# A change to a kernel

A Trainium2 kernel in raw Bass. Each change is traced through the code before it is run; then its result is given, and at the end why.

## The inputs

From the reference program:

~~~python
kernel_name = 'mk_seq_postln_d2_jaxref_r8_17c5dd'
~~~

The reference program's inputs, by name, type and shape:

~~~text
L0_attn_x: float32 [4, 512, 128]
L0_attn_Wq: float32 [128, 128]
L0_attn_bq: float32 [128]
L0_attn_Wk: float32 [128, 32]
L0_attn_bk: float32 [32]
L0_attn_Wv: float32 [128, 32]
L0_attn_bv: float32 [32]
L0_attn_ln_g: float32 [128]
L0_attn_ln_b: float32 [128]
L0_attn_Wo: float32 [128, 128]
L0_attn_bo: float32 [128]
L0_ffn_gate_w: float32 [8, 128]
L0_ffn_w1: float32 [8, 128, 704]
L0_ffn_w2: float32 [8, 704, 128]
L0_ffn_w3: float32 [8, 128, 704]
L1_attn_Wq: float32 [128, 64]
L1_attn_Wk: float32 [128, 64]
L1_attn_Wv: float32 [128, 128]
L1_ffn_W1: float32 [128, 512]
L1_ffn_b1: float32 [512]
L1_ffn_quantum_phases: float32 [512]
L1_ffn_quantum_weights_real: float32 [512]
L1_ffn_quantum_weights_imag: float32 [512]
L1_ffn_W2: float32 [512, 128]
L1_ffn_b2: float32 [128]
~~~

## The kernel

This version passes the check below. Parts that the changes do not touch are left out, as marked.

~~~python
from contextlib import ExitStack
import numpy as np
import concourse.bass as bass
from concourse import mybir
FP32 = mybir.dt.float32
FP32R = mybir.dt.float32r
BF16 = mybir.dt.bfloat16
I32 = mybir.dt.int32
ALU = mybir.AluOpType
ACT = mybir.ActivationFunctionType
AX = mybir.AxisListType
P = 128
B, S, D = 4, 512, 128
NT = S // P
H, G, HD = 4, 4, 8
NH = H * G
KV = H * HD
PARTS = 3
TERMS = PARTS * PARTS
ROWS = 96
E, FF0 = 4, 704
FULL = FF0 // P
TAIL = FF0 - FULL * P
NM = E * FF0 // P
DQ = 64
FF1 = 512
NF = FF1 // P
# ... lines 28 to 31 left out
TWO_PI = 2.0 * np.pi
PI_C1 = 6.28125
PI_C2 = float(np.float32(TWO_PI - PI_C1))
TURN = float(np.nextafter(np.float32(TWO_PI), np.float32(0)))
ROUND = 1.5 * 2.0 ** 23
RSQRT_SEED = float(0x5F3759DF)
MAX_GROUPS = [(qt, h0, hn) for qt, hn in ((0, 4), (1, 2), (2, 1), (3, 1)) for h0 in range(0, NH, hn)]
UNITS = [[(0, h, 0, 0), (3, h, 512, 384), (1, h, 640, 128)] for h in range(H)]
# ... lines 40 to 46 stand in the diff
W_TURNS = 10
N_FRONT = 39
N_BACK = 63
# ... lines 50 to 58 stand in the diff
    pairs = [(dst[:, 0:E * FULL, :].rearrange("p (e n) c -> p e (n c)", e=E), src[:, :, 0:FULL * P])]
    for m in range(E // 2):
        pairs.append((dst[:, E * FULL + m, :].rearrange("p (e c) -> p e c", e=2),
                      src[:, 2 * m:2 * m + 2, FULL * P:FF0]))
    return pairs
class Chain:
# ... lines 65 to 68 left out
    def mark(self, ins):
        self.n += 1
        ins.then_inc(self.sem, 1)
    def wait(self):
        self.eng.wait_ge(self.sem, self.base + self.n)
    def link(self, ins):
        self.mark(ins)
        self.wait()
    def end(self):
        assert self.n == self.per, (self.n, self.per)
def build(nc, x, Wq0, bq0, Wk0, bk0, Wv0, bv0, ln_g, ln_b, Wo0, bo0, gate_w, w1, w2, w3,
          Wq1, Wk1, Wv1, fW1, fb1, theta, w_real, w_imag, fW2, fb2, out):
    ctx = ExitStack()
    with ctx:
        def sb(name, shape, dt=FP32):
            return ctx.enter_context(nc.sbuf_tensor(name, shape, dt))
        def sem(name):
            return ctx.enter_context(nc.semaphore(name))
        ident = sb("ident", [P, P])
        ident_h = sb("ident_h", [P, P], BF16)
        future_h = sb("future_h", [P, 4, P], BF16)
        before = sb("before", [P, E, E])
# ... lines 91 to 96 left out
        theta_c, w_real_c, w_imag_c, fb1_c = (vecs[:, NF * n:NF * (n + 1)] for n in range(4))
# ... lines 98 to 112 left out
        th = sb("th", [P, 8, NF])
# ... lines 114 to 123 left out
        negmax = sb("negmax", [P, NT, NH])
        mrow = sb("mrow", [NH, S])
        mparts = sb("mparts", [NH, PARTS, S], BF16)
        hidT = sb("hidT", [P, NM, S])
        flat = hidT[:].rearrange("p a b -> p (a b)")
        probs = flat[:, 0:2 * NU * 1024].rearrange("p (a u n) -> p a u n", a=2, u=NU)
        stage = flat[:, 0:2 * E * FF0].rearrange("p (w e n) -> p w e n", w=2, e=E)
        uT = sb("uT", [P, G, S])
        rden0 = sb("rden0", [P, NT, NH])
        att = sb("att", [P, NT, D])
        attn = xT[:].rearrange("p (t d) -> p t d", t=NT)
        res1 = att
        x1 = sb("x1", [P, NT, D])
        x1T = sb("x1T", [P, S])
        x1_hi = sb("x1_hi", [P, S], FP32R)
        x1_lo = sb("x1_lo", [P, S], FP32R)
        lg = sb("lg", [P, NT, E])
        lgx = sb("lgx", [P, 4, NT, E])
        cmp4 = sb("cmp4", [P, 2, NT, E, E])
        lgs = sb("lgs", [P, NT])
        cw = sb("cw", [P, NT, E])
# ... lines 145 to 159 stand in the diff
        x3_hi, x3_lo = q1, k1a
        nmax1 = sb("nmax1", [P, 2, NT])
        den1 = sb("den1", [P, 2, NT])
        x3 = sb("x3", [P, NT, D])
        actT = uT
        y = sb("y", [P, NT, D])
# ... lines 166 to 169 left out
        ps = ctx.enter_context(nc.psum_tensor("ps", [P, 8, 512], FP32))
        q_scr = nc.dram_tensor("q_scr", (PARTS, HD, NH, S), BF16, kind="Internal").ap()
        k_scr = nc.dram_tensor("k_scr", (PARTS, HD, H, S), BF16, kind="Internal").ap()
# ... lines 173 to 195 left out
        pe_up = sem("pe_up")
# ... lines 197 to 199 left out
        act_x1T = sem("act_x1T")
# ... lines 201 to 203 left out
        dve_part = sem("dve_part")
        act_part = sem("act_part")
        dve_qk = sem("dve_qk")
        dve_max = sem("dve_max")
        dve_mrow = sem("dve_mrow")
# ... lines 209 to 213 left out
        dve_x1lo = sem("dve_x1lo")
        dve_lg = sem("dve_lg")
        dve_cw = sem("dve_cw")
        dve_hid = sem("dve_hid")
# ... lines 218 to 230 left out
        act_sin = sem("act_sin")
        act_relu = sem("act_relu")
        pool_x3 = sem("pool_x3")
        dve_y2 = sem("dve_y2")
        dve_x2 = sem("dve_x2")
        dve_x2T = sem("dve_x2T")
        dve_v1 = sem("dve_v1")
# ... lines 238 to 245 left out
        dve_act = sem("dve_act")
        dve_y = sem("dve_y")
        ch1 = sem("ch1")
        NG = len(MAX_GROUPS)
# ... lines 250 to 257 left out
        def first(b):
            return isinstance(b, int) and b == 0
        @block.sync
        def _(sp):
# ... lines 262 to 268 left out
            def restack(b):
# ... lines 270 to 274 left out
                for a in range(PARTS):
                    rows = slice(PARTS * HD * a, PARTS * HD * (a + 1))
                    sp.dma_start(qstack[rows], q_scr[a].rearrange("d h n -> d (h n)").unsqueeze(0)
                                 .to_broadcast([PARTS, HD, NH * S])).then_inc(qk_in, 16)
                sp.dma_start(kstack[0:TERMS * HD], k_scr.rearrange("c d h n -> (c d) (h n)").unsqueeze(0)
                             .to_broadcast([PARTS, PARTS * HD, H * S])).then_inc(qk_in, 16)
            def restack_max(b):
                sp.wait_ge(dve_mrow, 2 * b + 2)
                for a in range(PARTS):
                    sp.dma_start(qstack[ROWS + a:ROWS + a + 1], mparts[:, a, :]).then_inc(m_in, 16)
            def store(b):
                sp.wait_ge(dve_y, 1 * b + 1)
# ... lines 287 to 309 left out
            sp.dma_start(stage[:, 0], w1[0:E].rearrange("e d n -> d e n")).then_inc(w_up_in, 16)
            sp.dma_start(stage[:, 1], w3[0:E].rearrange("e d n -> d e n")).then_inc(w_up_in, 16)
# ... lines 312 to 333 left out
            sp.wait_ge(y_out, 16 * B + 1)
        @block.gpsimd
        def _(pool):
# ... lines 337 to 350 left out
            gp.affine_select(out=before[:], in_=before[:], compare_op=ALU.is_gt, fill=0.0, base=0,
                             pattern=[[1, E], [-1, E]], channel_multiplier=0).then_inc(w_pool, 1)
            gp.memset(vext[:, :, :, HD:HD + 1], 1.0).then_inc(w_pool, 1)
            pool.wait_ge(w_pool, 4)
            gp.tensor_copy(ident_h[:], ident[:]).then_inc(w_pool, 1)
            gp.memset(y[:, 0, 0:1], 0.0).then_inc(y_out, 1)
            def residual_x(b):
                pool.wait_ge(pe_proj, 4 * b + 1)
                gp.tensor_tensor(xres[:], xin[:], bo_r[:].unsqueeze(1).to_broadcast([P, NT, D]),
                                 ALU.add).then_inc(x_res, 1)
# ... lines 361 to 376 left out
            def residual_x3(b):
                pool.wait_ge(pe_x3, 1 * b + 1)
                gp.tensor_tensor(x3[:], x3[:], b2_r[:].unsqueeze(1).to_broadcast([P, NT, D]),
                                 ALU.add).then_inc(pool_x3, 1)
            pool.wait_ge(w_in, 16 * N_SMALL)
            residual_x(0)
            for n, (hi, lo) in enumerate(zip(up_hi, up_lo)):
                for k, (dst, src) in enumerate(tiles_of(lo, stage[:, n])):
                    pool.wait_ge(w_hi, 3 * n + k + 1)
                    gp.tensor_tensor(dst, src, tiles_of(hi, stage[:, n])[k][0].bitcast(FP32),
                                     ALU.subtract).then_inc(w_lo, 1)
            pool.wait_ge(w_hi, 7)
            gp.tensor_tensor(f1_lo[:], f1[:], f1_hi[:].bitcast(FP32), ALU.subtract).then_inc(w_lo, 1)
# ... lines 390 to 399 left out
        def _(act):
            sc = nc.scalar
            def xT_out(b):
# ... lines 403 to 405 left out
                sc.activation(xT[:], ps[:, 4, :], ACT.Copy).then_inc(act_xT, 1)
            def part(b, which, a):
                dst, src, bias, rows = ((qparts, ps[:, 7, :], bq_c, P),
                                        (kparts, ps[0:KV, 4, :], bk_c[0:KV], KV))[which]
                if a == 0:
                    act.wait_ge(pe_proj, 4 * b + 2 + which)
                    if which == 0 and not first(b):
                        act.wait_ge(qk_out, 16 * 2 * PARTS * b)
                    sc.activation(dst[:, a, :], src, ACT.Identity, bias=bias).then_inc(act_part, 1)
                else:
                    act.wait_ge(dve_part, 3 * b + 1 + which)
                    sc.activation(dst[:, a, :], part_f[0:rows, :], ACT.Copy).then_inc(act_part, 1)
            def exps(b, n):
# ... lines 419 to 422 left out
                if g < 2:
                    if u == 0 and not first(b):
# ... lines 425 to 428 left out
                sc.activation(probs[:, g % 2, u, :].rearrange("p (a n) -> p a n", a=2),
                              ps[:, pair:pair + 2, :], ACT.Exp, scale=SCALE0).then_inc(act_exp, 1)
            def zT_out(b):
                act.wait_ge(pe_tail, 4 * b + 1)
                sc.activation(zT[:], ps[:, 7, :], ACT.Identity, bias=lnb_c,
                              scale=lng_c).then_inc(act_zT, 1)
            def x1T_out(b):
# ... lines 436 to 444 stand in the diff
            def silus(b, m):
                act.wait_ge(pe_up, 2 * NM * b + 2 * m + 1)
                if not (first(b) and m < 2):
                    act.wait_ge(dve_hid, NM * b + m - 1)
                sc.activation(silu[:, m % 2, :], ps[:, 2 * (m % 2), :], ACT.Silu).then_inc(act_silu, 1)
            def qk1_out(b):
                act.wait_ge(pe_x2, 4 * b + 2)
                sc.activation(q1[:], ps[:, 6, :], ACT.Copy).then_inc(act_qk1, 1)
                act.wait_ge(pe_x2, 4 * b + 3)
                sc.activation(k1a[:], ps[:, 5, :], ACT.Copy).then_inc(act_qk1, 1)
            def exp1(b, n):
# ... lines 456 to 460 left out
                for t in range(t0, t0 + nt):
                    w = (t + 1) * P
                    last = sc.activation(prob1[n][:, col:col + w], ps[:, 5 + n % 2, col:col + w], ACT.Exp,
                                         bias=nmax1[:, 1, t:t + 1], scale=SCALE1,
                                         accum_out=den1[:, 0, t:t + 1])
                    col += w
                last.then_inc(act_p1, 1)
            def x3_out(b):
                act.wait_ge(pe_x3, 1 * b + 1)
# ... lines 470 to 483 stand in the diff
            xT_out(0)
            act.wait_ge(w_dve, 1)
            for which in range(2):
                for a in range(2):
                    part(0, which, a)
            act.wait_ge(w_up_in, 32)
            for n, hi in enumerate(up_hi):
                for dst, src in tiles_of(hi, stage[:, n]):
                    sc.activation(dst, src, ACT.Copy).then_inc(w_hi, 1)
            sc.activation(f1_hi[:], f1[:], ACT.Copy).then_inc(w_hi, 1)
            act.wait_ge(w_dve, W_TURNS)
            sc.activation(th[:, 4:6, :], th[:, 2:4, :], ACT.Sin, scale=TURN).then_inc(w_act, 1)
            def element(b, more, back):
                prev = b - 1
                for n in range(NQ):
                    exps(b, n)
                    if back and n == X1[1]:
                        qk1_out(prev)
                    for k in range(NB1):
                        if back and A1[k] == n:
                            exp1(prev, k)
# ... lines 505 to 532 stand in the diff
            element(B - 1, False, True)
            last = B - 1
            qk1_out(last)
            for n in range(NB1):
                exp1(last, n)
            x3_out(last)
            hidden1_out(last, 0)
            hidden1_out(last, 1)
            for f in range(NF):
                sines(last, f)
                rectify(last, f)
                if f + 2 < NF:
# ... lines 545 to 551 stand in the diff
                mm(dst, hi, vlo, start=False, stop=False)
                return mm(dst, lo, vhi, start=False, stop=True)
            def cols(t):
                return slice(t * P, (t + 1) * P)
            def project(b):
                pe.wait_ge(x_in, 16 * b + 16)
                if not first(b):
                    pe.wait_ge(dve_lg, 2 * b - 1)
                for t in range(NT):
                    last = tr(ps[:, 4, cols(t)], xin[:, t, :], ident[:])
                last.then_inc(pe_proj, 1)
            def project_qk(b):
                pe.wait_ge(act_xT, 1 * b + 1)
                mm(ps[:, 7, :], wq0[:], xT[:], start=True, stop=True).then_inc(pe_proj, 1)
                mm(ps[0:KV, 4, :], wk0[:], xT[:], start=True, stop=True).then_inc(pe_proj, 1)
            def project_v(b):
                pe.wait_ge(dve_part, 3 * b + 1)
                for t in range(NT):
                    last = mm(ps[:, 7, KV * t:KV * (t + 1)], xT[:, cols(t)], wv0[:], start=True, stop=True)
# ... lines 571 to 586 stand in the diff
                       start=True, stop=False)
                    last = mm(dst[:, qt * P:n], ident_h[:], future_h[:, 0, :], start=False, stop=True)
                last.then_inc(pe_max, 1)
# ... lines 590 to 604 stand in the diff
                    n_q = S - q0
                    last = mm(ps[:, pair + col // 512, col % 512:col % 512 + n_q], kstack[:, h, cols(kb)],
                              qstack[:, H * g + h, q0:S], start=True, stop=True)
                last.then_inc(pe_unit, 1)
            def values(b, g, k):
                bank = (7, 4)[g % 2]
                if k == 0:
# ... lines 612 to 620 stand in the diff
                for kb in ((0,), (1, 3), (2,))[k]:
                    for h in range(H):
                        u, col, q0 = PLACE[kb, h]
                        last = mm(ps[32 * h:32 * h + 32, bank, q0:S], vext[:, kb, h, :],
                                  probs[:, g % 2, u, col:col + S - q0], start=(kb == 0), stop=(kb == 2))
                if k == 2:
                    last.then_inc(pe_av, 1)
            def transpose_o(b, t):
# ... lines 629 to 632 left out
                for g in range(G):
                    last = tr(ps[:, (7, 4)[t % 2], cols(g)], uT[:, g, cols(t)], ident[:])
                last.then_inc(pe_o, 1)
            def transpose_z(b):
                pe.wait_ge(dve_z, 1 * b + 1)
                for t in range(NT):
                    last = tr(ps[:, 7, cols(t)], attn[:, t, :], ident[:])
                last.then_inc(pe_tail, 1)
            def project_out(b):
                pe.wait_ge(act_zT, 1 * b + 1)
                for t in range(NT):
                    last = mm(ps[:, 4, cols(t)], zT[:, cols(t)], wo0[:], start=True, stop=True)
                last.then_inc(pe_tail, 1)
            def transpose_x1(b):
                pe.wait_ge(dve_x1, 1 * b + 1)
                for t in range(NT):
# ... lines 649 to 655 stand in the diff
            def experts_up(b, m):
                pair = 2 * (m % 2)
                if m == 0:
                    pe.wait_ge(dve_x1lo, 1 * b + 1)
                    pe.wait_ge(act_exp, NQ * (b + 1))
                if m >= 2:
                    pe.wait_ge(dve_hid, NM * b + m - 1)
                for n in range(2):
                    split3(ps[:, pair + n, :], up_hi[n][:, m, :], up_lo[n][:, m, :],
                           x1_hi[:], x1_lo[:]).then_inc(pe_up, 1)
# ... lines 666 to 677 stand in the diff
                    last.then_inc(pe_down, 1)
            def project1(b, k):
                if k == 0:
                    pe.wait_ge(dve_x2, 1 * b + 1)
                    for t in range(NT):
                        last = tr(ps[:, 5, cols(t)], x2[:, t, :], ident[:])
                    last.then_inc(pe_x2, 1)
                elif k == 1:
                    pe.wait_ge(dve_x2T, 1 * b + 1)
                    mm(ps[:, 6, :], wq1[:].rearrange("p a d -> p (a d)"), x2T[:], start=True, stop=True).then_inc(pe_x2, 1)
                    mm(ps[:, 5, :], wk1[:].rearrange("p a d -> p (a d)"), x2T[:], start=True, stop=True).then_inc(pe_x2, 1)
                else:
                    pe.wait_ge(dve_q1, 1 * b + 1)
                    for t in range(NT):
                        last = mm(ps[:, 6, cols(t)], x2T[:, cols(t)], wv1[:], start=True, stop=True)
                    last.then_inc(pe_x2, 1)
            def scores1(b, n):
# ... lines 695 to 697 left out
                elif n == 1:
                    pe.wait_ge(dve_v1, 1 * b + 1)
# ... lines 700 to 726 left out
            def transpose_x3(b):
                pe.wait_ge(dve_x3, 1 * b + 1)
                for t in range(NT):
                    last = tr(ps[:, 6, cols(t)], x3[:, t, :], ident[:])
                last.then_inc(pe_x3, 1)
            def hidden1(b, f):
                if f == 0:
                    pe.wait_ge(dve_x3lo, 1 * b + 1)
                if f >= 2:
                    pe.wait_ge(act_h1, NF * b + f - 1)
                split3(ps[:, 5 + f % 2, :], f1_hi[:, cols(f)], f1_lo[:, cols(f)],
                       x3_hi[:], x3_lo[:]).then_inc(pe_h1, 1)
            def output1(b, f):
                if f == 0:
                    pe.wait_ge(act_h1, NF * b + 3)
                pe.wait_ge(act_relu, NF * b + f + 1)
                for t in range(NT):
                    last = mm(ps[:, 5, cols(t)], actT[:, f, cols(t)], f2[:, f, :], start=(f == 0 and t == 0),
                              stop=(f == NF - 1), skip_group_check=True)
                if f == NF - 1:
                    last.then_inc(pe_y, 1)
            pe.wait_ge(w_pool, Z_CONST)
            pe.wait_ge(w_in, 16 * N_SMALL)
            tr(ps[:, 5, 0:N_VEC], vec_rows[:], ident[0:N_VEC, 0:N_VEC]).then_inc(w_pe, 1)
# ... lines 751 to 753 left out
            def element(b, more, back):
                prev = b - 1
                chunk = 0
                for j in range(NG):
                    scores_for_max(b, j)
                    if back and j in DOWN_AT:
                        experts_down(prev, chunk // E, chunk % E)
                        chunk += 1
                transpose_max(b)
                while back and chunk < NT * E:
                    experts_down(prev, chunk // E, chunk % E)
                    chunk += 1
                for n in range(NQ):
# ... lines 767 to 769 left out
                    for step, at in ((project1, X1), (scores1, S1), (transpose_p1, T1), (values1, V1)):
                        for k in range(len(at)):
                            if back and at[k] == n:
                                step(prev, k)
                for k in range(3):
# ... lines 775 to 791 stand in the diff
                    experts_up(b, m)
# ... lines 793 to 807 stand in the diff
            element(0, True, False)
            with pe.Fori(1, B - 1) as b:
# ... lines 810 to 827 stand in the diff
            front = Chain(dve, ch0, N_FRONT)
            back = Chain(dve, ch1, N_BACK)
            def per_tile(ap):
                return ap.unsqueeze(2).to_broadcast([P, NT, D])
            def layer_norm(chain, n, src, dst, done, stages=range(LN_STAGES)):
                s = ln_s[n]
                for k in stages:
# ... lines 835 to 840 left out
                    elif k == 1:
# ... lines 842 to 850 left out
                    elif k < LN_STAGES - 1:
                        if k % 3 == 1:
                            ins = ve.tensor_tensor(s[:, 2, :], s[:, 1, :], s[:, 1, :], ALU.mult)
                        elif k % 3 == 2:
                            ins = ve.scalar_tensor_tensor(s[:, 3, :], s[:, 2, :], -0.5, s[:, 0, :],
                                                          ALU.mult, ALU.mult)
                        else:
                            ins = ve.scalar_tensor_tensor(s[:, 1, :], s[:, 3, :], 1.5, s[:, 1, :],
# ... lines 859 to 865 left out
            def part_rest(b, which, a):
                dst, src, bias, rows = ((qparts, ps[:, 7, :], bq_c, P),
                                        (kparts, ps[0:KV, 4, :], bk_c[0:KV], KV))[which]
                work = part_f[0:rows, :]
                dve.wait_ge(act_part, 4 * b + 2 * which + a)
                if a == 1:
                    if which:
                        dve.wait_ge(dve_qk, 2 * b + 1)
                    ve.scalar_tensor_tensor(work, src, bias, dst[:, 0, :], ALU.add,
                                            ALU.subtract).then_inc(dve_part, 1)
                else:
                    ve.tensor_tensor(dst[:, 2, :], work, dst[:, 1, :], ALU.subtract).then_inc(dve_qk, 1)
            def values_in(b):
                dve.wait_ge(pe_proj, 4 * b + 4)
                if not first(b):
                    dve.wait_ge(pe_av, G * b)
                ve.tensor_tensor(vext[:, :, :, 0:HD],
                                 ps[:, 7, 0:NT * KV].rearrange("p (t h d) -> p t h d", t=NT, h=H),
                                 bv_r[:].rearrange("p (a h d) -> p a h d", a=1, h=H).to_broadcast([P, NT, H, HD]),
                                 ALU.add).then_inc(dve_part, 1)
            def maxima(b, j):
                qt, h0, hn = MAX_GROUPS[j]
                n = (qt + 1) * P
                dve.wait_ge(pe_max, NG * b + j + 1)
# ... lines 890 to 903 stand in the diff
            def uT_out(b, g):
                dve.wait_ge(pe_av, G * b + g + 1)
                ve.tensor_copy(uT[:, g, :], ps[:, (7, 4)[g % 2], :]).then_inc(dve_uT, 1)
            def divide(b, t):
                dve.wait_ge(pe_o, NT * b + t + 1)
                if t == 0 and not first(b):
                    dve.wait_ge(dve_z, 1 * b)
                heads = ps[:, (7, 4)[t % 2], :].rearrange("p (h c) -> p h c", c=32)
                front.link(ve.reciprocal(rden0[:, t, :], heads[:, :, HD]))
                ve.tensor_tensor(att[:, t, :].rearrange("p (h c) -> p h c", c=HD), heads[:, :, 0:HD],
                                 rden0[:, t, :].unsqueeze(2).to_broadcast([P, NH, HD]),
                                 ALU.mult).then_inc(dve_o, 1)
            def norm_z(b, k):
                if k == 0:
                    dve.wait_ge(dve_o, NT * (b + 1))
                    if not first(b):
                        dve.wait_ge(pe_tail, 4 * b)
                layer_norm(front, 0, att, attn, dve_z, (k,))
            def norm_x1(b, k):
                if k == 0:
                    dve.wait_ge(pe_tail, 4 * b + 2)
                    dve.wait_ge(x_res, 1 * b + 1)
                    ve.tensor_tensor(res1[:].rearrange("p t d -> p (t d)"), ps[:, 4, :],
                                     xres[:].rearrange("p t d -> p (t d)"), ALU.add).then_inc(dve_wo, 1)
                    dve.wait_ge(dve_wo, 1 * b + 1)
                    if not first(b):
# ... lines 930 to 939 stand in the diff
                if k == 0:
                    dve.wait_ge(pe_tail, 4 * b + 4)
                    ve.tensor_copy(lg[:].rearrange("p t e -> p (t e)"), ps[:, 4, 0:NT * E]).then_inc(dve_lg, 1)
                elif k == 1:
                    dve.wait_ge(dve_lg, 2 * b + 1)
                    ve.tensor_tensor(cmp4[:, 0], other, own, ALU.is_gt)
                    front.mark(ve.tensor_tensor(cmp4[:, 1], other, own, ALU.is_equal))
                else:
                    front.wait()
                if k == 2:
                    front.mark(ve.tensor_tensor(cmp4[:, 1].rearrange("p t e j -> p t (e j)"),
                                                cmp4[:, 1].rearrange("p t e j -> p t (e j)"),
                                                before[:].rearrange("p e j -> p (e j)").unsqueeze(1)
                                                .to_broadcast([P, NT, E * E]), ALU.mult))
# ... lines 954 to 963 left out
                elif k == 8:
                    ve.tensor_tensor(lgx[:, 2], lg[:], lgs[:].unsqueeze(2).to_broadcast([P, NT, E]),
                                     ALU.subtract).then_inc(dve_lg, 1)
            def gate_weights(b):
                dve.wait_ge(act_gate, 1 * b + 1)
                ve.scalar_tensor_tensor(cw[:], lgx[:, 3], 1.0, lgx[:, 0], ALU.add, ALU.mult).then_inc(dve_cw, 1)
            def expert_hidden(b, m):
                dve.wait_ge(act_silu, NM * b + m + 1)
                dve.wait_ge(pe_up, 2 * NM * b + 2 * m + 2)
                if m == 0:
                    dve.wait_ge(pe_av, G * (b + 1))
                ve.tensor_tensor(hidT[:, m, :], silu[:, m % 2, :], ps[:, 2 * (m % 2) + 1, :],
                                 ALU.mult).then_inc(dve_hid, 1)
            def mix(b, t):
                if t == 0:
                    back.begin(b)
                    dve.wait_ge(dve_cw, 1 * b + 1)
# ... lines 981 to 987 stand in the diff
                        back.link(ins)
                ins.then_inc(dve_y2, 1)
            def norm_x2(b):
                dve.wait_ge(dve_y2, NT * (b + 1))
                layer_norm(back, 1, res, x2, dve_x2)
            def x2T_out(b):
                dve.wait_ge(pe_x2, 4 * b + 1)
# ... lines 995 to 1001 stand in the diff
                                 ALU.subtract).then_inc(dve_q1, 1)
                dve.wait_ge(act_qk1, 2 * b + 2)
                ve.tensor_copy(k1b[64:P, :], ps[64:P, 5, :])
                back.link(ve.tensor_tensor(k1b[0:64, :], ps[0:64, 5, :], k1a[0:64, :].bitcast(FP32),
                                           ALU.subtract))
                ve.tensor_tensor(k1a[64:P, :], ps[64:P, 5, :], k1a[64:P, :].bitcast(FP32),
                                 ALU.subtract).then_inc(dve_k1, 1)
            def maximum1(b, n):
# ... lines 1010 to 1018 left out
                ve.tensor_scalar(nmax1[:, 1, t0:t0 + nt], nmax1[:, 0, t0:t0 + nt], SCALE1, None,
                                 ALU.mult).then_inc(dve_m1, 1)
            def probs_out1(b, n):
# ... lines 1022 to 1026 left out
                ve.tensor_copy(probT1[n][:, 0:w], ps[:, 5 + n % 2, 0:w]).then_inc(dve_pT, 1)
            def attend1(b, n):
                t0, nt = GROUPS1[n]
                dve.wait_ge(act_p1, NB1 * b + n + 1)
                back.link(ve.reciprocal(den1[:, 1, t0:t0 + nt], den1[:, 0, t0:t0 + nt]))
                dve.wait_ge(pe_av1, NB1 * b + n + 1)
                for t in range(t0, t0 + nt):
                    last = ve.scalar_tensor_tensor(res[:, t, :], ps[:, 5 + n % 2, (t - t0) * D:(t - t0 + 1) * D],
                                                   den1[:, 1, t:t + 1], x2[:, t, :], ALU.mult, ALU.add)
                last.then_inc(dve_r3, 1)
            def norm_x3(b, k):
                if k == 0:
                    dve.wait_ge(dve_r3, NB1 * (b + 1))
                layer_norm(back, 1, res, x3, dve_x3, (k,))
            def x3_lower(b):
# ... lines 1042 to 1048 stand in the diff
                        dve.wait_ge(dve_ang, NF * b + f)
                    back.mark(ve.tensor_scalar(ang_n[:], a, ROUND, ROUND, ALU.add, ALU.subtract))
                else:
                    back.wait()
# ... lines 1053 to 1060 stand in the diff
                    dve.wait_ge(pool_x3, 1 * b + 1)
                    back.link(ve.tensor_tensor(res[:].rearrange("p t d -> p (t d)"), ps[:, 5, :],
                                               x3[:].rearrange("p t d -> p (t d)"), ALU.add))
                    dve.wait_ge(y_out, 16 * b + 1)
                layer_norm(back, 1, res, y, dve_y, (k,))
                if k == LN_STAGES - 1:
                    back.end()
            def prepare():
                k = [1]
                def step(ins):
                    k[0] += 1
                    ins.then_inc(w_dve, 1)
                    dve.wait_ge(w_dve, k[0])
                step(ve.tensor_scalar(th[:, 6, :], theta_c, 1.0 / TWO_PI, None, ALU.mult))
# ... lines 1075 to 1087 left out
                step(ve.scalar_tensor_tensor(th[:, 0, :], fb1_c, 0.1 / TWO_PI, th[:, 2, :], ALU.mult, ALU.add))
                step(ve.scalar_tensor_tensor(th[:, 1, :], th[:, 6, :], 0.1, w_imag_c, ALU.mult, ALU.mult))
# ... lines 1090 to 1096 left out
            dve.wait_ge(w_dve, 1)
            for which in range(2):
                part_rest(0, which, 1)
                part_rest(0, which, 2)
            values_in(0)
# ... lines 1102 to 1120 stand in the diff
                uT_out(b, 0)
                if has_back:
                    v1_out(prev)
                    maximum1(prev, 0)
                    maximum1(prev, 1)
# ... lines 1126 to 1128 left out
                if has_back:
# ... lines 1130 to 1134 left out
                if has_back:
                    attend1(prev, 2)
                    for k in range(X3_EARLY):
                        norm_x3(prev, k)
                uT_out(b, 3)
                for t in range(NT):
# ... lines 1141 to 1178 stand in the diff
                        norm_out(prev, 2 * (m - OUT_AT) + 1)
            element(0, True, False)
            with dve.Fori(1, B - 1) as b:
                element(b, True, True)
            element(B - 1, False, True)
            last_b = B - 1
            for t in range(NT):
                mix(last_b, t)
            norm_x2(last_b)
            x2T_out(last_b)
            qk_halves1(last_b)
            v1_out(last_b)
            for k in (0, 2):
                for step in (maximum1, probs_out1, attend1):
# ... lines 1193 to 1225 left out
~~~

## The check

Each version is built for the chip and then run in the instruction-level simulator with its race detector on. The run must end, and the outputs must be finite and agree with the reference within bounds. A version can fail by a data race, a semaphore race, a deadlock, NaN or inf, wrong values, a read of memory that it has not written, or a refusal by the build. The simulator fills memory that was never written with NaN and refuses most reads of bytes that still belong to an earlier tile. The race detector takes semaphore waits and drains, with what follows from them, as order. Queue order serves between TensorE's matmuls and transposes, except in the row-tile case below; on another engine it does not order a compute instruction's write after an earlier compute instruction's read, whatever the distance. It also counts as data races, when nothing orders them, two engines on one PSUM bank and 32-partition quadrant, reads included; two matmuls from different row tiles of one tiling mode into one bank and quadrant; and two Pool instructions in which different Q7 cores both read or both write the same 16 partitions, the cores being counted from each operand's start partition. A wait on an engine's compute instruction covers its earlier compute instructions. Most reads of SBUF or PSUM bytes last written under another tensor's name are refused, padding included.

## Change 1, to the kernel above

~~~diff
--- before.py
+++ after.py
@@ -40,7 +40,7 @@
 UNITS.append([(2, h, 256 * h, 256) for h in range(H)])
 NU = len(UNITS)
 PLACE = {(kb, h): (u, col, q0) for u, unit in enumerate(UNITS) for kb, h, col, q0 in unit}
-MAX_BANKS = (4, 7, 0, 1, 2, 3)
+DOWN_BANKS = (5, 6, 7, 4)
 GROUPS1 = [(0, 2), (2, 1), (3, 1)]
 NB1 = len(GROUPS1)
 EXPERT_TILES = [[FULL * e + j for j in range(FULL)] + [E * FULL + e // 2] for e in range(E)]
@@ -50,9 +50,8 @@
 X1, S1, T1, V1, A1 = (4, 6, 8), (9, 10, 16), (13, 14, 18), (14, 15, 19), (11, 12, 17)
 DOWN_EARLY = 12
 LN_STAGES = 14
-X3_EARLY = 9
-ANGLE_AT = (6, 7, 9, 10)
-OUT_AT = 13
+X3_EARLY = 5
+OUT_AT = 14
 DOWN_AT = [(n + 1) * 44 // DOWN_EARLY - 2 for n in range(DOWN_EARLY)]
 N_VEC = 4 * NF + E + 4
 def tiles_of(dst, src):
@@ -145,15 +144,13 @@
         silu = sb("silu", [P, 2, S])
         res = sb("res", [P, NT, D])
         x2 = sb("x2", [P, NT, D])
-        two_a = sb("two_a", [P, 2, S])
-        x2T = two_a[:, 0, :]
-        v1 = two_a[:, 1, :].rearrange("p (t d) -> p t d", t=NT)
-        hid1 = two_a
-        two_b = sb("two_b", [P, 2, S])
-        ang = two_b
+        four = sb("four", [P, 4, S])
+        x2T = four[:, 0, :]
+        v1 = four[:, 1, :].rearrange("p (t d) -> p t d", t=NT)
+        ang = four
         ang_n = sb("ang_n", [P, S])
-        prob1 = (two_b[:, 0, :], ang_n[:], two_b[:, 0, :])
-        probT1 = (two_b[:, 1, :], two_a[:, 0, :], two_b[:, 1, :])
+        prob1 = (four[:, 2, :], ang_n[:], four[:, 2, :])
+        probT1 = (four[:, 3, :], four[:, 0, :], four[:, 3, :])
         q1 = sb("q1", [P, S], FP32R)
         k1a = sb("k1a", [P, S], FP32R)
         k1b = sb("k1b", [P, S], FP32R)
@@ -436,9 +433,8 @@
                 act.wait_ge(pe_tail, 4 * b + 3)
                 if not first(b):
                     act.wait_ge(pe_up, 2 * NM * b)
-                    act.wait_ge(dve_x1lo, 1 * b)
+                sc.activation(x1_hi[:], ps[:, 7, :], ACT.Copy).then_inc(act_x1T, 1)
                 sc.activation(x1T[:], ps[:, 7, :], ACT.Copy).then_inc(act_x1T, 1)
-                sc.activation(x1_hi[:], ps[:, 7, :], ACT.Copy).then_inc(act_x1T, 1)
             def gate_tanh(b):
                 act.wait_ge(dve_lg, 2 * b + 2)
                 sc.activation(lgx[:, 3], lgx[:, 2], ACT.Tanh).then_inc(act_gate, 1)
@@ -470,14 +466,12 @@
                 sc.activation(x3_hi[:], ps[:, 6, :], ACT.Copy).then_inc(act_x3, 1)
             def hidden1_out(b, f):
                 act.wait_ge(pe_h1, NF * b + f + 1)
-                if f >= 2:
-                    act.wait_ge(dve_act, NF * b + f - 1)
-                sc.activation(hid1[:, f % 2, :], ps[:, 5 + f % 2, :], ACT.Identity, bias=fb1_c[:, f:f + 1])
-                sc.activation(ang[:, f % 2, :], ps[:, 5 + f % 2, :], ACT.Identity, bias=th[:, 0, f:f + 1],
+                sc.activation(actT[:, f, :], ps[:, 5 + f % 2, :], ACT.Identity, bias=fb1_c[:, f:f + 1])
+                sc.activation(ang[:, f, :], ps[:, 5 + f % 2, :], ACT.Identity, bias=th[:, 0, f:f + 1],
                               scale=0.1 / TWO_PI).then_inc(act_h1, 1)
             def sines(b, f):
                 act.wait_ge(dve_ang, NF * b + f + 1)
-                sc.activation(ang[:, f % 2, :], ang[:, f % 2, :], ACT.Sin, scale=TURN).then_inc(act_sin, 1)
+                sc.activation(ang[:, f, :], ang[:, f, :], ACT.Sin, scale=TURN).then_inc(act_sin, 1)
             def rectify(b, f):
                 act.wait_ge(dve_act, NF * b + f + 1)
                 sc.activation(actT[:, f, :], actT[:, f, :], ACT.Relu).then_inc(act_relu, 1)
@@ -505,28 +499,25 @@
                 zT_out(b)
                 if back:
                     x3_out(prev)
+                x1T_out(b)
+                if back:
                     hidden1_out(prev, 0)
                     hidden1_out(prev, 1)
-                    for f in range(2):
-                        sines(prev, f)
-                x1T_out(b)
-                if back:
-                    hidden1_out(prev, 2)
-                    hidden1_out(prev, 3)
-                    rectify(prev, 0)
-                    rectify(prev, 1)
-                    for f in range(2, NF):
-                        sines(prev, f)
                 for m in range(NM):
                     silus(b, m)
-                    if more and m == 0:
+                    if back and m in (0, 1):
+                        hidden1_out(prev, m + 2)
+                    if more and m == 2:
                         xT_out(b + 1)
-                    if back and m in (1, 2):
-                        rectify(prev, m + 1)
-                    if m == 5:
+                    if back and m == 3:
+                        for f in range(NF):
+                            sines(prev, f)
+                    if back and 5 <= m < 9:
+                        rectify(prev, m - 5)
+                    if m == 6:
                         gate_tanh(b)
-                    if more and 3 <= m < 7:
-                        part(b + 1, (m - 3) // 2, (m - 3) % 2)
+                    if more and 6 <= m < 10:
+                        part(b + 1, (m - 6) // 2, (m - 6) % 2)
             element(0, True, False)
             with act.Fori(1, B - 1) as b:
                 element(b, True, True)
@@ -545,7 +536,6 @@
                     hidden1_out(last, f + 2)
         @block.tensor
         def _(pe):
-            last_b = B - 1
             mm, tr = nc.tensor.matmul, nc.tensor.transpose
             def split3(dst, hi, lo, vhi, vlo):
                 mm(dst, hi, vhi, start=True, stop=False)
@@ -571,16 +561,13 @@
                 last.then_inc(pe_proj, 1)
             def scores_for_max(b, j):
                 qt, h0, hn = MAX_GROUPS[j]
-                n, bank = (qt + 1) * P, MAX_BANKS[j % len(MAX_BANKS)]
+                n, bank = (qt + 1) * P, j % 4
                 if j == 0:
                     pe.wait_ge(qk_in, 16 * (PARTS + 1) * (b + 1))
-                    pe.wait_ge(dve_part, 3 * b + 2)
-                elif j == 1:
-                    pe.wait_ge(dve_part, 3 * b + 3)
-                elif j >= len(MAX_BANKS):
-                    pe.wait_ge(dve_max, NG * b + j + 1 - len(MAX_BANKS))
-                elif j == 2 and not first(b):
-                    pe.wait_ge(dve_hid, NM * b)
+                if j >= 4:
+                    pe.wait_ge(dve_max, NG * b + j - 3)
+                elif j in (0, 2) and not first(b):
+                    pe.wait_ge(dve_hid, NM * b - 1 + j // 2)
                 for k in range(hn):
                     dst = ps[:, bank, k * n:(k + 1) * n]
                     mm(dst, qstack[0:ROWS, h0 + k, cols(qt)], kstack[0:ROWS, (h0 + k) % H, 0:n],
@@ -590,15 +577,13 @@
             def transpose_max(b):
                 pe.wait_ge(dve_max, NG * (b + 1))
                 for t in range(NT):
-                    last = tr(ps[0:NH, 4, cols(t)], negmax[:, t, :], ident[:])
+                    last = tr(ps[0:NH, 0, cols(t)], negmax[:, t, :], ident[:])
                 last.then_inc(pe_mrow, 1)
             def exact_unit(b, n):
                 g, u = n // NU, n % NU
                 pair = 2 * (n % 2)
                 if n == 0:
                     pe.wait_ge(m_in, 16 * PARTS * (b + 1))
-                if n == 0:
-                    pe.wait_ge(dve_max, NG * (b + 1))
                 if n >= 2:
                     pe.wait_ge(act_exp, NQ * b + n - 1)
                 for kb, h, col, q0 in UNITS[u]:
@@ -612,9 +597,7 @@
                     pe.wait_ge(pool_mask, NQ * b + NU * g + H)
                     if g == 0:
                         pe.wait_ge(dve_part, 3 * b + 3)
-                    elif g == 1:
-                        pe.wait_ge(dve_mrow, 2 * b + 1)
-                    else:
+                    elif g >= 2:
                         pe.wait_ge(dve_uT, G * b + g - 1)
                 elif k == 2:
                     pe.wait_ge(pool_mask, NQ * b + NU * (g + 1))
@@ -649,7 +632,7 @@
                     last = tr(ps[:, 7, cols(t)], x1[:, t, :], ident[:])
                 last.then_inc(pe_tail, 1)
             def gate(b):
-                pe.wait_ge(act_x1T, 2 * b + 1)
+                pe.wait_ge(act_x1T, 2 * b + 2)
                 for t in range(NT):
                     last = mm(ps[:, 4, E * t:E * (t + 1)], x1T[:, cols(t)], gateT, start=True, stop=True)
                 last.then_inc(pe_tail, 1)
@@ -666,12 +649,8 @@
             def experts_down(b, t, e):
                 if t == 0 and e == 0:
                     pe.wait_ge(dve_hid, NM * (b + 1))
-                    if b is last_b:
-                        pe.wait_ge(dve_y, b)
-                if t >= 2 and e == 0:
-                    pe.wait_ge(dve_y2, NT * b + t - 1)
                 for j, tile in enumerate(EXPERT_TILES[e]):
-                    last = mm(ps[:, 5 + t % 2, cols(e)], hidT[:, tile, cols(t)],
+                    last = mm(ps[:, DOWN_BANKS[t], cols(e)], hidT[:, tile, cols(t)],
                               down[:, e * (FULL + 1) + j, :], start=(e == 0 and j == 0),
                               stop=(j == FULL), skip_group_check=True)
                 if e == E - 1:
@@ -775,17 +754,14 @@
                     values(b, G - 1, k)
                 for t in range(NT):
                     transpose_o(b, t)
-                if back:
-                    transpose_x3(prev)
                 transpose_z(b)
                 project_out(b)
                 if back:
+                    transpose_x3(prev)
+                transpose_x1(b)
+                if back:
                     hidden1(prev, 0)
                     hidden1(prev, 1)
-                transpose_x1(b)
-                if back:
-                    hidden1(prev, 2)
-                    hidden1(prev, 3)
                 if first(b):
                     pe.wait_ge(w_lo, 7)
                 for m in range(NM):
@@ -793,15 +769,15 @@
                     if m == 1:
                         gate(b)
                         if back:
-                            output1(prev, 0)
-                            output1(prev, 1)
+                            hidden1(prev, 2)
+                            hidden1(prev, 3)
                         if more:
                             project(b + 1)
-                    if more and m == 2:
+                    if more and m == 5:
                         project_qk(b + 1)
-                    if back and m in (4, 5):
-                        output1(prev, m - 2)
-                    if more and m == 8:
+                    if back and 9 <= m < 13:
+                        output1(prev, m - 9)
+                    if more and m == 12:
                         project_v(b + 1)
                 if first(b):
                     pe.wait_ge(w_down_in, 16 * 2 * E)
@@ -810,18 +786,18 @@
                 element(b, True, True)
             element(B - 1, False, True)
             for chunk in range(NT * E):
-                experts_down(last_b, chunk // E, chunk % E)
+                experts_down(B - 1, chunk // E, chunk % E)
             for k in range(3):
-                project1(last_b, k)
+                project1(B - 1, k)
             for k in (0, 2):
                 for step in (scores1, transpose_p1, values1):
                     for n in range(k, min(k + 2, NB1)):
-                        step(last_b, n)
-            transpose_x3(last_b)
+                        step(B - 1, n)
+            transpose_x3(B - 1)
             for f in range(NF):
-                hidden1(last_b, f)
+                hidden1(B - 1, f)
             for f in range(NF):
-                output1(last_b, f)
+                output1(B - 1, f)
         @block.vector
         def _(dve):
             ve = nc.vector
@@ -890,14 +866,14 @@
                 if j == 0 and not first(b):
                     dve.wait_ge(pe_mrow, 1 * b)
                 ve.tensor_reduce(negmax[:, qt, h0:h0 + hn],
-                                 ps[:, MAX_BANKS[j % len(MAX_BANKS)], 0:hn * n].rearrange("p (h n) -> p h n", h=hn),
+                                 ps[:, j % 4, 0:hn * n].rearrange("p (h n) -> p h n", h=hn),
                                  axis=AX.X, op=ALU.max, negate=True).then_inc(dve_max, 1)
             def max_parts(b):
                 dve.wait_ge(pe_mrow, 1 * b + 1)
                 if not first(b):
                     dve.wait_ge(m_in, 16 * PARTS * b)
-                front.link(ve.tensor_copy(mparts[:, 0, :], ps[0:NH, 4, :]))
-                ve.tensor_tensor(mrow[:], ps[0:NH, 4, :], mparts[:, 0, :], ALU.subtract).then_inc(dve_mrow, 1)
+                front.link(ve.tensor_copy(mparts[:, 0, :], ps[0:NH, 0, :]))
+                ve.tensor_tensor(mrow[:], ps[0:NH, 0, :], mparts[:, 0, :], ALU.subtract).then_inc(dve_mrow, 1)
                 dve.wait_ge(dve_mrow, 2 * b + 1)
                 front.link(ve.tensor_copy(mparts[:, 1, :], mrow[:]))
                 ve.tensor_tensor(mparts[:, 2, :], mrow[:], mparts[:, 1, :], ALU.subtract).then_inc(dve_mrow, 1)
@@ -930,10 +906,8 @@
                         dve.wait_ge(dve_y2, NT * b)
                 layer_norm(front, 0, res1, x1, dve_x1, (k,))
             def x1_lower(b):
-                dve.wait_ge(act_x1T, 2 * b + 2)
-                if not first(b):
-                    dve.wait_ge(pe_up, 2 * NM * b)
-                ve.tensor_tensor(x1_lo[:], x1T[:], x1_hi[:].bitcast(FP32), ALU.subtract).then_inc(dve_x1lo, 1)
+                dve.wait_ge(act_x1T, 2 * b + 1)
+                ve.tensor_tensor(x1_lo[:], ps[:, 7, :], x1_hi[:].bitcast(FP32), ALU.subtract).then_inc(dve_x1lo, 1)
             def gate_choice(b, k):
                 other = lg[:].unsqueeze(2).to_broadcast([P, NT, E, E])
                 own = lg[:].unsqueeze(3).to_broadcast([P, NT, E, E])
@@ -981,7 +955,7 @@
                 dve.wait_ge(pe_down, NT * b + t + 1)
                 src = x1
                 for e in range(E):
-                    ins = ve.scalar_tensor_tensor(res[:, t, :], ps[:, 5 + t % 2, e * D:(e + 1) * D],
+                    ins = ve.scalar_tensor_tensor(res[:, t, :], ps[:, DOWN_BANKS[t], e * D:(e + 1) * D],
                                                   cw[:, t, e:e + 1], src[:, t, :], ALU.mult, ALU.add)
                     src = res
                     if e < E - 1:
@@ -995,7 +969,7 @@
                 ve.tensor_copy(x2T[:], ps[:, 5, :]).then_inc(dve_x2T, 1)
             def v1_out(b):
                 dve.wait_ge(pe_x2, 4 * b + 4)
-                ve.tensor_copy(two_a[:, 1, :], ps[:, 6, :]).then_inc(dve_v1, 1)
+                ve.tensor_copy(four[:, 1, :], ps[:, 6, :]).then_inc(dve_v1, 1)
             def qk_halves1(b):
                 dve.wait_ge(act_qk1, 2 * b + 1)
                 ve.tensor_tensor(q1[64:P, :], ps[64:P, 6, :], q1[64:P, :].bitcast(FP32),
@@ -1042,7 +1016,7 @@
                 dve.wait_ge(act_x3, 1 * b + 1)
                 ve.tensor_tensor(x3_lo[:], ps[:, 6, :], x3_hi[:].bitcast(FP32), ALU.subtract).then_inc(dve_x3lo, 1)
             def angle(b, f, k):
-                a = ang[:, f % 2, :]
+                a = ang[:, f, :]
                 if k == 0:
                     dve.wait_ge(act_h1, NF * b + f + 1)
                     if f:
@@ -1053,8 +1027,8 @@
                     ve.tensor_tensor(a, a, ang_n[:], ALU.subtract).then_inc(dve_ang, 1)
             def activate(b, f):
                 dve.wait_ge(act_sin, NF * b + f + 1)
-                ve.scalar_tensor_tensor(actT[:, f, :], ang[:, f % 2, :], th[:, 1, f:f + 1],
-                                        hid1[:, f % 2, :], ALU.mult, ALU.add).then_inc(dve_act, 1)
+                ve.scalar_tensor_tensor(actT[:, f, :], ang[:, f, :], th[:, 1, f:f + 1],
+                                        actT[:, f, :], ALU.mult, ALU.add).then_inc(dve_act, 1)
             def norm_out(b, k):
                 if k == 0:
                     dve.wait_ge(pe_y, 1 * b + 1)
@@ -1102,19 +1076,14 @@
             def element(b, more, has_back):
                 prev = b - 1
                 front.begin(b)
-                t = 0
                 for j in range(NG):
                     maxima(b, j)
-                    if has_back and (t + 1) * E <= DOWN_EARLY and j == DOWN_AT[(t + 1) * E - 1] + 3:
-                        mix(prev, t)
-                        t += 1
                 max_parts(b)
                 if first(b):
                     prepare()
                 if has_back:
-                    while t < NT:
+                    for t in range(NT):
                         mix(prev, t)
-                        t += 1
                     norm_x2(prev)
                     x2T_out(prev)
                     qk_halves1(prev)
@@ -1141,38 +1110,37 @@
                     divide(b, t)
                 for k in range(LN_STAGES):
                     norm_z(b, k)
-                    if has_back and X3_EARLY + k < LN_STAGES:
-                        norm_x3(prev, X3_EARLY + k)
+                if has_back:
+                    for k in range(X3_EARLY, LN_STAGES):
+                        norm_x3(prev, k)
+                for k in range(LN_STAGES):
+                    norm_x1(b, k)
                 if has_back:
                     x3_lower(prev)
-                for k in range(LN_STAGES):
-                    norm_x1(b, k)
-                    if has_back and k in ANGLE_AT:
-                        n = ANGLE_AT.index(k)
-                        angle(prev, n // 2, n % 2)
-                if has_back:
-                    activate(prev, 0)
-                    activate(prev, 1)
                 x1_lower(b)
                 if has_back:
-                    for f in (2, 3):
+                    for f in (0, 1):
                         angle(prev, f, 0)
                         angle(prev, f, 1)
                 for m in range(NM):
-                    if m == 0:
+                    expert_hidden(b, m)
+                    if m == 1:
                         gate_choice(b, 0)
-                    expert_hidden(b, m)
-                    if has_back and m in (0, 1):
-                        activate(prev, 2 + m)
-                    if more and 3 <= m < 7:
-                        part_rest(b + 1, (m - 3) // 2, 1 + (m - 3) % 2)
-                    if 1 <= m < 5:
-                        for k in (2 * m - 1, 2 * m):
+                    if has_back and m in (1, 2):
+                        angle(prev, m + 1, 0)
+                        angle(prev, m + 1, 1)
+                    if has_back and m in (3, 4):
+                        activate(prev, 2 * m - 6)
+                        activate(prev, 2 * m - 5)
+                    if 2 <= m < 6:
+                        for k in (2 * m - 3, 2 * m - 2):
                             gate_choice(b, k)
-                    if m == 6:
+                    if m == 7:
                         gate_weights(b)
                         front.end()
-                    if more and m == 9:
+                    if more and 6 <= m < 10:
+                        part_rest(b + 1, (m - 6) // 2, 1 + (m - 6) % 2)
+                    if more and m == 13:
                         values_in(b + 1)
                     if has_back and OUT_AT <= m < OUT_AT + LN_STAGES // 2:
                         norm_out(prev, 2 * (m - OUT_AT))
~~~

### Trace

1. Hunks in diff order.
- Constants: `MAX_BANKS` is replaced by `DOWN_BANKS = (5, 6, 7, 4)`; `X3_EARLY` 9 to 5, `OUT_AT` 13 to 14, `ANGLE_AT` removed.
- Buffers: `two_a` and `two_b` become `four`; `hid1` goes and `actT` (`uT`) takes its place.
- `x1T_out`: `x1_hi` is written first and the wait on `dve_x1lo` removed.
- `hidden1_out`, `sines`, `angle`, `activate`: slot f instead of f % 2, and the `dve_act` wait goes.
- ACT, PE and DVE element order: interleaving moved.
- Max scores: banks j % 4; `transpose_max` and `max_parts` use bank 0.
- `values`: the g == 1 wait goes. `gate` now waits `2 * b + 2`.
- `experts_down` and `mix`: one bank per t.
- `x1_lower`: waits `act_x1T` at `2 * b + 1` and reads `ps[:, 7, :]`.

2. Max scores. j = 0..3 fill banks 0 to 3; j = 4 waits `dve_max` at NG*b + 1, so bank 0 has been reduced. For b = 1, j = 0 waits `dve_hid` at 22 - 1 = 21. That covers hidden tiles 0 to 20, and tile 20 is the last on banks 0 and 1. j = 2 waits for 22, tile 21, banks 2 and 3. `transpose_max` waits for all of `dve_max`. `exact_unit` 0 writes banks 0 and 1 after `m_in`, whose loads wait `dve_mrow` at 2b + 2, after the bank 0 reads. The removed `dve_part` waits protected banks 4 and 7, which the max scores no longer use.

3. Down projection. Chunks run on banks 5, 6, 7, 4 for t = 0..3. Does the missing `dve_y2` wait matter? Each t owns a bank, so no t overwrites another's sum. The first chunk waits `dve_hid` at NM*(b+1), which is DVE's m = 21; it covers `values_in` (bank 7, m = 13), the `part_rest` reads (m = 6..9) and the `norm_out` read of bank 5 (m = 14). `experts_down` precedes the exact units, and `project1` k = 0 waits `dve_x2`, after all of `mix`. In `element` it sits at n = 4, as `X1` gives; the line placing `values` for g = 0 is left out, so its exact relation to that wait cannot be read here.

4. Sizes. `four` is 4 × 512 × 4 = 8 KiB per partition, as the two 4 KiB tensors together were. No growth, and every view (`x2T`, `v1`, `ang`, `prob1`, `probT1`) carries the one name `four`.

5. `hidden1_out` now writes `actT[:, f]`, which is `uT`. Can a reader of `uT` still be live? `transpose_o` reads it on PE; ACT has passed `pe_tail` at 4b + 3 in `x1T_out`, which PE issues after `transpose_o`, and a wait covers earlier instructions of that engine. `activate` reads and writes the same elements after `act_sin`, and `rectify` waits `dve_act`. Order holds.

6. Can the new interleaving deadlock? PE runs `project_out`, `transpose_x3` (waits `dve_x3`), `transpose_x1` (waits `dve_x1`), `hidden1` 0 and 1 (wait `dve_x3lo`). DVE runs `norm_z`, the rest of `norm_x3`, `norm_x1`, `x3_lower`, `x1_lower`. `norm_x1` needs `pe_tail` 4b + 2, issued before `transpose_x3`. ACT runs `x3_out`, `x1T_out`, `hidden1_out` 0 and 1; `x3_lower` needs only `x3_out`. No cycle.

7. Later trips. PE's `hidden1` 2 and 3 come at m = 1 and need `act_h1` at 4b + 1 and 4b + 2, already reachable. ACT takes them after silus 0 and 1. DVE angles 2 and 3 follow expert_hidden 1 and 2; the sines at m = 3 need `dve_ang` up to 4, given at DVE m = 2. `activate` runs at DVE m = 3 and 4, `rectify` at ACT m = 5..8, `output1` at PE m = 9..12, `norm_out` from m = 14. `project` at m = 1 waits `dve_lg` 2b + 1, which DVE gives at m = 1 after hidden tile 1, whose up projection PE has already issued. No engine waits on something behind itself.

8. Now `x1T_out` beside `x1_lower`. ACT runs `sc.activation(x1_hi[:], ps[:, 7, :], ACT.Copy).then_inc(act_x1T, 1)` and next `sc.activation(x1T[:], ps[:, 7, :], ACT.Copy).then_inc(act_x1T, 1)`. For b = 0 the counts are 1 after `x1_hi` and 2 after `x1T`. DVE does `dve.wait_ge(act_x1T, 2 * b + 1)`, that is 1, then reads `ps[:, 7, :]` into the subtraction. The value 1 proves only that the `x1_hi` copy has finished. The `x1T` copy is then starting or running on the same bank 7, all 128 partitions, while DVE reads those quadrants.

9. Does anything else order the two reads? The ACT side has no wait between its two activations, and no DVE semaphore holds the second one back. DVE's earlier waits in `norm_x1` concern `pe_tail` 4b + 2, before `transpose_x1`. `gate` waits for 2b + 2, but that is PE. For b = 1, DVE waits for 3 and the second copy gives 4: the same gap. The Trainium skill's page on PSUM says ScalarE and VectorE reads of one bank and quadrant collide, reads against reads included, and the hardware does not arbitrate. The check counts that as a data race. The old code avoided this by waiting for 2b + 2 and reading `x1T` from SBUF.

10. Do other ACT and DVE pairs show the same thing? `part` makes ACT wait for `dve_part`, which DVE's read of bank 7 increments, before it reads `part_f` and, later, bank 4; `qk1_out` uses bank 6, then bank 5, with DVE taking bank 5 only at 2b + 2; `hidden1_out` increments on its second read. Those are kept apart. The removed `dve_x1lo` wait is covered: `pe_up` at 2*NM*b follows `experts_up` m = 0, which waited `dve_x1lo`.

11. Ranking. The bank 7 overlap of the `x1T` copy with `x1_lower` is unordered in element 0, the first trip, on every schedule, and both reads are whole-bank. No deadlock, refusal or unwritten read was found before it. The forecast is a data race reported on PSUM bank 7 between ScalarE and VectorE; values would otherwise likely agree.

Verdict before the run: it fails with a data race (chance of passing: 4 in 100).

### Result

The version failed with a data race.

~~~text
PsumBankConflict: PSUM bank conflict (core 0): DVE READ(ps) and the earlier Activation READ(ps) both use PSUM bank 7, partitions 0-31, and nothing orders them: the earlier instruction is Activation instruction #36 and engine DVE is only synchronized with Activation instructions through #35.
Prior Instruction I-594 : ACT Activation out=[dt.float32@x1T_set:[[512, 128], [1, 512]]] in=[dt.float32@ps_set+3584:[[4096, 128], [1, 512]], 0, 1, 0] func=ActivationFunctionType.Copy  update:S[act_x1T]++1
Current Instruction I-3940 : DVE TensorTensor wait:S[act_x1T]>=1 out=[dt.float32r@x1_lo_set:[[512, 128], [1, 512]]] in=[dt.float32@ps_set+3584:[[4096, 128], [1, 512]], dt.float32@x1_hi_set:[[512, 128], [1, 512]]] op=AluOpType.subtract  update:S[dve_x1lo]++1
~~~

## Trying a fix

Steps 8 and 9 found this: Activation instruction #36 is the `x1T` copy, and the DVE subtraction's `act_x1T` wait for 1 reaches only #35, the `x1_hi` copy. `x1_lower` must wait for `2 * b + 2`; its direct read of bank 7 can then stay.

~~~diff
--- before.py
+++ after.py
@@ -907,5 +907,5 @@
                 layer_norm(front, 0, res1, x1, dve_x1, (k,))
             def x1_lower(b):
-                dve.wait_ge(act_x1T, 2 * b + 1)
+                dve.wait_ge(act_x1T, 2 * b + 2)
                 ve.tensor_tensor(x1_lo[:], ps[:, 7, :], x1_hi[:].bitcast(FP32), ALU.subtract).then_inc(dve_x1lo, 1)
             def gate_choice(b, k):
~~~

Both Activation reads of bank 7 now precede the DVE read in every element. `experts_up` at m = 0 still waits for `dve_x1lo`, so later TensorE writes to bank 7 follow it. Both copies need only `pe_tail` and old `pe_up` counts, so the higher wait closes no cycle. The main risk is a second fault hidden behind this early one, in the moved interleaving or at left-out lines; recounted waits for banks 4 to 7 and for `four` hold. Chance of passing: 85 in 100.

The patched version passed the check.

The run confirms that the raised count removes the race and that no second fault in the moved interleaving fails the check; no chip run was made. The patch cures the fault: both ACT reads of bank 7 end before the subtraction starts. It keeps the direct read from `ps[:, 7, :]` and gives up the lowered wait, and with it any overlap of `x1_lower` with the `x1T` copy. The raised count is not the only possible mend: a wait for `dve_x1lo` at `b + 1` between the two copies in `x1T_out` would order the same pair the other way.

## Why change 1 failed

The deciding rule, that two engines on one bank and quadrant need an order with reads included, is in the check and on the Trainium skill's PSUM page. Before the change `x1_lower` waited for both copies and read `x1T` from SBUF. A run on a chip could go wrong: the page reports that overlapping ScalarE and VectorE reads raised `PSUM_COLLISION` on 20 of 20 executes and mostly returned wrong data. This kernel on a chip: not run.

The trace in hindsight. Step 8 decided it: the value 1 "proves only that the `x1_hi` copy has finished", and step 9 found no other order. Both hold.

Step 4 is false where it says "every view (`x2T`, `v1`, `ang`, `prob1`, `probT1`) carries the one name `four`": the middle entry of `prob1` is `ang_n[:]`, a separate tensor. The finding does not rest on it.

Step 3 left the placing of `values` for g = 0 open because its line is left out. The patched version, which differs only in the count of one wait in `x1_lower`, passed, which settles that doubt for the check.

To carry over. When a read is moved from an SBUF copy to the PSUM bank itself or its wait is lowered, check whether any instruction of another engine that no order covers still reads or writes that bank and quadrant; two reads of one bank and quadrant by ScalarE and VectorE need an order too.
